# A change to a kernel

A Trainium2 kernel in raw Bass. Each change is traced through the code before it is run; then its result is given, and at the end why.

## The inputs

From the reference program:

~~~python
kernel_name = 'mk_macaron_d1_jaxref_r4_acb5e0'
_drawn_inputs = setup_inputs
def setup_inputs(seed: int=0):
    np.random.seed(seed)
    _w = jnp.asarray
    def _L0_attn_setup():
        import jax, jax.numpy as jnp
        import numpy as np
        B, S, D, H = (2, 512, 256, 16)
        DK = D // H
        NEG = -65504.0
        key = jax.random.key(seed)
        ks = jax.random.split(key, 5)
        scale = 1.0 / np.sqrt(D)
        return {'x': jax.random.normal(ks[0], (B, S, D), dtype=jnp.float32), 'W_q': jax.random.normal(ks[1], (D, D), dtype=jnp.float32) * scale, 'W_k': jax.random.normal(ks[2], (D, D), dtype=jnp.float32) * scale, 'W_v': jax.random.normal(ks[3], (D, D), dtype=jnp.float32) * scale, 'W_o': jax.random.normal(ks[4], (D, D), dtype=jnp.float32) * scale}
    _L0_attn_in = _L0_attn_setup()
    def _L0_ffn_setup():
        import jax, jax.numpy as jnp
        import numpy as np
        B, S, D = (4, 1024, 256)
        H = 1024
        RH = 256
        E = 16
        K = 2
        NS = 1
        def _swiglu(x, w1, w2, w3):
            return jax.nn.silu(x @ w1) * (x @ w2) @ w3
        key = jax.random.key(seed)
        ks = jax.random.split(key, 9)
        s = 0.02
        return {'x': jax.random.normal(ks[0], (B, S, D), dtype=jnp.float32), 'router_w': jax.random.normal(ks[1], (D, E), dtype=jnp.float32) * s, 'expert_bias': jnp.zeros((E,), dtype=jnp.float32), 'shared_w1': jax.random.normal(ks[2], (NS, D, H), dtype=jnp.float32) * s, 'shared_w2': jax.random.normal(ks[3], (NS, D, H), dtype=jnp.float32) * s, 'shared_w3': jax.random.normal(ks[4], (NS, H, D), dtype=jnp.float32) * s, 'routed_w1': jax.random.normal(ks[5], (E, D, RH), dtype=jnp.float32) * s, 'routed_w2': jax.random.normal(ks[6], (E, D, RH), dtype=jnp.float32) * s, 'routed_w3': jax.random.normal(ks[7], (E, RH, D), dtype=jnp.float32) * s}
    _L0_ffn_in = _L0_ffn_setup()
    _d = {'L0_attn_x': _L0_attn_in['x'], 'L0_attn_W_q': _L0_attn_in['W_q'], 'L0_attn_W_k': _L0_attn_in['W_k'], 'L0_attn_W_v': _L0_attn_in['W_v'], 'L0_attn_W_o': _L0_attn_in['W_o'], 'L0_ffn_router_w': _L0_ffn_in['router_w'], 'L0_ffn_expert_bias': _L0_ffn_in['expert_bias'], 'L0_ffn_shared_w1': _L0_ffn_in['shared_w1'], 'L0_ffn_shared_w2': _L0_ffn_in['shared_w2'], 'L0_ffn_shared_w3': _L0_ffn_in['shared_w3'], 'L0_ffn_routed_w1': _L0_ffn_in['routed_w1'], 'L0_ffn_routed_w2': _L0_ffn_in['routed_w2'], 'L0_ffn_routed_w3': _L0_ffn_in['routed_w3']}
    _x0 = _d['L0_attn_x']
    _d['L0_attn_x'] = jax.random.normal(jax.random.fold_in(jax.random.key(seed), 1), (8, 512, 256), dtype=_x0.dtype)
    del _x0
    return _d
def setup_inputs(seed=0):
    import zlib
    import numpy as np
    out = dict(_drawn_inputs(seed))
    spreads = {'L0_ffn_expert_bias': (0.0, 0.54)}
    factors = {'L0_ffn_router_w': 5.86,
     'L0_ffn_routed_w1': 4.339,
     'L0_ffn_routed_w2': 4.295,
     'L0_ffn_routed_w3': 4.292}
    for name, (base, spread) in spreads.items():
        noise = np.random.default_rng([zlib.crc32(name.encode()), seed]).standard_normal(out[name].shape)
        drawn = base * np.exp(spread * noise) if base else spread * noise
        out[name] = jnp.asarray(drawn.astype(out[name].dtype))
    for name, factor in factors.items():
        out[name] = (out[name] * factor).astype(out[name].dtype)
    return out
~~~

## The kernel

This version passes the check below. Parts that the changes do not touch are left out, as marked.

~~~python
import math
from contextlib import ExitStack
import concourse.bass as bass
from concourse import mybir
P = 128
F32 = mybir.dt.float32
F32R = mybir.dt.float32r
BF16 = mybir.dt.bfloat16
I32 = mybir.dt.int32
U32 = mybir.dt.uint32
ALU = mybir.AluOpType
ACT = mybir.ActivationFunctionType
AX = mybir.AxisListType
CT = 4
CHUNK = CT * P
EPS = 1e-5
TOPK = 2
class Shapes:
    def __init__(self, x, router_w, shared_w1, routed_w1):
        self.B, self.S, self.D = x.shape
# ... lines 21 to 30 left out
        self.NB = -(-most // 4) * 4
# ... lines 32 to 43 left out
def setup(nc, z, g, dram):
    with ExitStack() as ctx:
# ... lines 46 to 51 left out
        def _(pool):
# ... lines 53 to 58 left out
            done(nc.gpsimd.affine_select(out=g.ident[:], in_=g.ident[:], compare_op=ALU.not_equal, fill=1.0,
                                         base=0, pattern=[[-1, P]], channel_multiplier=1))
            done(nc.gpsimd.memset(g.before[:], 1.0))
            done(nc.gpsimd.affine_select(out=g.before[:], in_=g.before[:], compare_op=ALU.is_gt, fill=0.0,
                                         base=0, pattern=[[1, P]], channel_multiplier=-1))
            done(nc.gpsimd.memset(g.ones[:], 1.0))
            done(nc.gpsimd.memset(g.zero[:], 0.0))
# ... lines 66 to 68 left out
            done(nc.gpsimd.iota(g.blk_i[:], pattern=[[1, z.NB]], base=0, channel_multiplier=0))
# ... lines 70 to 74 left out
        def _(sp):
# ... lines 76 to 80 left out
            load(g.rw[:], dram.router_w.rearrange("(k p) e -> p k e", p=P))
            load(g.bias[:], dram.expert_bias.rearrange("(o e) -> o e", o=1).to_broadcast([P, E]))
            sp.wait_ge(loaded, n)
def norm_first(nc, z, g, dram, x_src):
    with ExitStack() as ctx:
# ... lines 86 to 108 left out
        def _(sp):
# ... lines 110 to 113 left out
            def store(c, c2, u, more):
                sp.wait_ge(normed, c + 1)
                sp.sem_inc(g.held, 1)
                sp.dma_start(dram.xn[bass.ds(c * CHUNK, CHUNK), :].rearrange("(t p) d -> p t d", p=P), xn[:, u]
# ... lines 118 to 124 left out
                sp.dma_start(dram.xnT[:, :, bass.ds(c * CHUNK, CHUNK)], xnT[:, u]).then_inc(xn_out[u], 16)
# ... lines 126 to 228 left out
def feed_forward(nc, z, g, dram, tag, x_src, fill, out):
    KD, KR, E, NT, RH = z.KD, z.KR, z.E, z.NT, z.RH
    TE = NT * E
    NB, NC = z.NB, z.NC
    BEHIND = NC - 3
    with ExitStack() as ctx:
# ... lines 235 to 254 left out
        hparts = m.sb("hparts", [P, 2, 2, CHUNK], F32R)
# ... lines 256 to 261 left out
        bexp = m.sb("bexp", [1, NB])
        bexp_i = m.sb("bexp_i", [1, NB], I32)
        slot_f = m.sb("slot_f", [P, NT, TOPK])
        xq = m.sb("xq", [P, 4, CT // 2, z.D])
        bcmp = early([NB, E])[0:1]
        xs = rawx[:].rearrange("p k (s d) -> p (k s) d", d=z.D)
# ... lines 268 to 310 left out
        xs_ld = m.sems("xs_ld", 4)
# ... lines 312 to 316 left out
        th_done = m.sem("th_done")
        hT_ev = m.sem("hT_ev")
        dn_done = m.sem("dn_done")
        y_done = m.sem("y_done")
        y_st = m.sems("y_st", 4)
        acc_ld = m.sems("acc_ld", 2)
        y_ld = m.sems("y_ld", GS)
        mid = m.sem("mid")
        summed = m.sem("summed")
        out_st = m.sems("out_st", 2)
        block = ctx.enter_context(nc.Block())
        LAST = NB + 1
        def steps(eng, body):
            for r in range(4):
                body(0, r, lambda lag, n=r: 0 <= n - lag < NB)
            assert (NB // 4 - 2) % 3 == 0
            with eng.Fori(0, (NB // 4 - 2) // 3) as turn:
                for part in range(3):
                    for r in range(4):
                        body(turn * 3 + (part + 1), r, lambda lag: True)
            for n in range(NB - 4, LAST + 1):
                body(n // 4, n % 4, lambda lag, n=n: 0 <= n - lag < NB)
        def chunks_before(eng, body):
            for c in range(BEHIND):
                body(c, c // 2, c % 2, c == 0, False)
        def chunks_behind(eng, body):
            for c in range(BEHIND, NC):
                body(c, c // 2, c % 2, c == BEHIND, c == NC - 1)
        HALF = z.SH // 2
        cols = [(w, h) for h in range(2) for w in range(2)]
        PIECES = ([(raw12[:, :, w, h * HALF:(h + 1) * HALF], sw12[:, :, :, w, h * HALF:(h + 1) * HALF])
                   for w, h in cols]
                  + [(raw3[:, h * (z.JS // 2):(h + 1) * (z.JS // 2)], sw3[:, :, h * (z.JS // 2):(h + 1) * (z.JS // 2)])
                     for h in range(2)])
        @block.sync
        def _(sp):
            def load_x(c):
                sp.dma_start(rawx[:], dram.xnT[:, :, bass.ds(c * CHUNK, CHUNK)]).then_inc(rawx_ld, 16)
            def load_res(c, u):
                sp.dma_start(xr[:, u], x_src[bass.ds(c * CHUNK, CHUNK), :].rearrange("(t p) d -> p t d", p=P)
                             ).then_inc(xr_ld[u], 16)
            def store(c, u):
                sp.wait_ge(sh_done, c * 4 + 8)
                sp.sem_inc(g.held, 1)
                sp.dma_start(dram.sh[bass.ds(c * CHUNK, CHUNK), :].rearrange("(t p) d -> p t d", p=P), xr[:, u]
                             ).then_inc(sh_st[u], 16)
            load_x(0)
            wsrc = [w.rearrange("(k p) n -> p k n", p=P) for w in (dram.shared_w1, dram.shared_w2, dram.shared_w3)]
            for i, (w, h) in enumerate(cols):
                sp.dma_start(PIECES[i][0], wsrc[w][:, :, h * HALF:(h + 1) * HALF]).then_inc(sw_in[i], 16)
            for h in range(2):
                sp.dma_start(PIECES[4 + h][0], wsrc[2][:, h * (z.JS // 2):(h + 1) * (z.JS // 2), :]
                             ).then_inc(sw_in[4 + h], 16)
            load_res(0, 0)
            load_res(1, 1)
            sp.wait_ge(x_lo, 1)
            load_x(1)
            PER = E // (BEHIND - 1)
            assert PER * (BEHIND - 1) == E
            def load_expert(e):
                for dst, src in ((ew12[:, e, :, 0:RH], dram.routed_w1), (ew12[:, e, :, RH:], dram.routed_w2),
                                 (ew3[:, e], dram.routed_w3)):
                    sp.dma_start(dst, src[e].rearrange("(k p) n -> p k n", p=P)).then_inc(ew_in, 16)
            def fetch(q, r):
                sp.wait_ge(tx_done, q * 4 + r + 1)
                sp.sem_inc(g.held, 1)
                sp.dma_start(xs[:, r], dram.xs[bass.ds(q * (4 * P) + r * P, P), :]).then_inc(xs_ld[r], 16)
            def put(q, r):
                sp.wait_ge(y_done, q * 4 + r + 3)
                sp.sem_inc(g.held, 1)
                sp.dma_start(dram.ys[bass.ds(q * (4 * P) + r * P, P), :], yr[:, r]).then_inc(y_st[r], 16)
            for c in range(2, BEHIND + 1):
                sp.wait_ge(x_lo, c)
                load_x(c)
                if c == 2:
                    sp.wait_ge(weighed, 1)
                    sp.wait_ge(w_lo, 4)
                for e in range((c - 2) * PER, (c - 1) * PER):
                    load_expert(e)
                store(c - 2, c % 2)
                if c < BEHIND:
                    sp.wait_ge(sh_st[c % 2], c // 2 * 16)
                    load_res(c, c % 2)
            sp.wait_ge(x_lo, BEHIND + 1)
            sp.wait_ge(all_scat, 1)
            for r in range(4):
                fetch(0, r)
            store(BEHIND - 1, (BEHIND - 1) % 2)
            with sp.Fori(0, NB // 4 - 1) as q:
                for r in range(4):
                    fetch(q + 1, r)
                    put(q, r)
            for r in range(4):
                put(NB // 4 - 1, r)
            sp.wait_ge(tx_done, NB + 4)
            load_x(BEHIND + 1)
            for i in range(NC - BEHIND):
                sp.dma_start(xb[:, i], x_src[bass.ds((BEHIND + i) * CHUNK, CHUNK), :].rearrange("(t p) d -> p t d", p=P)
                             ).then_inc(xb_ld[i], 16)
            for u in range(2):
                sp.wait_ge(sh_st[u], 16 * ((BEHIND + 1 - u) // 2))
            def load_acc(c, u):
                sp.dma_start(acc[:, u], dram.sh[bass.ds(c * CHUNK, CHUNK), :].rearrange("(t p) d -> p t d", p=P)
                             ).then_inc(acc_ld[u], 16)
            def store_out(c, u, src):
                sp.dma_start(out[bass.ds(c * CHUNK, CHUNK), :].rearrange("(t p) d -> p t d", p=P), src
                             ).then_inc(out_st[u], 16)
            load_acc(0, 0)
            load_acc(1, 1)
            sp.wait_ge(x_lo, BEHIND + 2)
            load_x(BEHIND + 2)
            for c in range(BEHIND):
                sp.wait_ge(summed, c + 1)
                store_out(c, c % 2, acc[:, c % 2])
                if c + 2 < BEHIND:
                    sp.wait_ge(out_st[c % 2], c // 2 * 16 + 16)
                    load_acc(c + 2, c % 2)
            for c in range(BEHIND, NC):
                sp.wait_ge(summed, c + 1)
                sp.wait_ge(sh_done, c * CT + CT + 4)
                store_out(c, c % 2, xb[:, c - BEHIND])
            for r in range(4):
                sp.wait_ge(y_st[r], 16 * (NB // 4 + 1))
            for u in range(2):
                sp.wait_ge(out_st[u], 16 * (NC // 2))
        @block.gpsimd
        def _(pool):
            for i, (raw, parts) in enumerate(PIECES[2:]):
                pool.wait_ge(w_hi, i + 3)
                nc.gpsimd.tensor_tensor(parts[:, 1], raw, parts[:, 0], ALU.subtract).then_inc(w_lo, 1)
            HT = CT // 2
            NH = NT // HT
            def load(h):
                pool.dma_start(xq[:, h % 4], dram.xn[bass.ds(h * HT * P, HT * P), :].rearrange("(t p) d -> p t d", p=P)
                               ).then_inc(xq_ld[h % 4], 16)
            def send(h):
                pool.wait_ge(xq_ld[h % 4], 16 * (h // 4 + 1))
                pool.sem_inc(g.held, 1)
                for t in range(HT):
                    for k in range(TOPK):
                        at = TOPK * (h * HT + t) + k
                        nc.gpsimd.indirect_dma_start(
                            dram.xs, bass.IndirectOffsetOnAxis(ap=g.slot[:, at:at + 1], axis=0),
                            xq[:, h % 4, t, :], None).then_inc(scat[h % 4], 16)
            per = 16 * HT * TOPK
            for h in range(4):
                load(h)
            if fill:
                pool.wait_ge(g.filled, 16 * (NB // 8))
                pool.sem_inc(g.held, 1)
            pool.wait_ge(placed, 1)
            pool.sem_inc(g.held, 1)
            for h in range(NH):
                send(h)
                if h >= 1 and h + 3 < NH:
                    pool.wait_ge(scat[(h - 1) % 4], per * ((h - 1) // 4 + 1))
                    load(h + 3)
            for s in range(4):
                pool.wait_ge(scat[s], per * (NH // 4))
            pool.sem_inc(all_scat, 1)
            def gather(c):
                if c >= GS:
                    pool.wait_ge(summed, c - (GS - 1))
                    pool.sem_inc(g.held, 1)
                for t in range(CT):
                    for k in range(TOPK):
                        at = TOPK * (c * CT + t) + k
                        nc.gpsimd.indirect_dma_start(
                            yg[:, c % GS, t, k, :], None, dram.ys,
                            bass.IndirectOffsetOnAxis(ap=g.slot[:, at:at + 1], axis=0)
                        ).then_inc(y_ld[c % GS], 16)
            for r in range(4):
                pool.wait_ge(y_st[r], 16 * (NB // 4 + 1))
                pool.sem_inc(g.held, 1)
            for c in range(NC):
                gather(c)
        @block.scalar
        def _(act):
            def split_x(c, u):
                act.wait_ge(rawx_ld, c * 16 + 16)
                nc.scalar.copy(xparts[:, u, 0], rawx[:]).then_inc(x_hi, 1)
            nc.scalar.activation(score.rearrange("p t e -> p (t e)"), g.logits[:], ACT.Sigmoid).then_inc(scored, 1)
            split_x(0, 0)
            for i, (raw, parts) in enumerate(PIECES):
                act.wait_ge(sw_in[i], 16)
                nc.scalar.copy(parts[:, 0], raw).then_inc(w_hi, 1)
            if fill:
                for b0 in range(0, NB, 8):
                    act.dma_start(dram.xs[b0 * P:(b0 + 8) * P, :].rearrange("(b p) d -> p b d", p=P),
                                  g.zero[:].rearrange("p (o d) -> p o d", o=1).to_broadcast([P, 8, z.D])
                                  ).then_inc(g.filled, 16)
            def chunk(c, c2, u, fresh, last):
                for j in range(z.JS):
                    n = c * z.JS + j
                    act.wait_ge(a_done, n + 1)
                    nc.scalar.activation(sil[:, j % 2, :], psA[j % 2][:, :], ACT.Silu).then_inc(s_done, 1)
                    act.wait_ge(h_done, n + 3)
                    nc.scalar.copy(hparts[:, j % 2, 0], hid[:, j % 2]).then_inc(h_hi, 1)
                    if j == 2 and not last:
                        split_x(c + 1, 1 - u)
            chunks_before(act, chunk)
            act.sem_inc(xT_ev, 1)
            def step(q, r, has):
                i = q * 4 + r
                if has(0):
                    act.wait_ge(rup_done, i + 3)
                    nc.scalar.activation(silr[:, r % 2, :], rUp[r % 2][:, 0:RH], ACT.Silu).then_inc(rs_done, 1)
                if has(-1):
                    evacuate(i + 1, (r + 1) % 2)
            def evacuate(i, s):
                act.wait_ge(tx_done, i + 5)
                act.wait_ge(rup_done, i + 1)
                nc.scalar.copy(xsT[:, s, :], rTx[:, 0:KD * P]).then_inc(xT_ev, 1)
            evacuate(0, 0)
            steps(act, step)
            chunks_behind(act, chunk)
        @block.vector
        def _(dve):
            dve.sem_inc(h_done, 2)
            dve.sem_inc(sh_done, 4)
            n = [0]
            def link(ins):
                n[0] += 1
                ins.then_inc(rt, 1)
                dve.wait_ge(rt, n[0])
            v = nc.vector
            over_t = lambda a: a.rearrange("p (o e) -> p o e", o=1).to_broadcast([P, NT, E])
            over_e = lambda a: a.rearrange("p (t o) -> p t o", o=1).to_broadcast([P, NT, E])
            def low_x(u, c):
                dve.wait_ge(x_hi, c + 1)
                v.tensor_tensor(xparts[:, u, 1], rawx[:], xparts[:, u, 0], ALU.subtract).then_inc(x_lo, 1)
            def largest(k):
                link(v.tensor_reduce(top[:, k, :], sel, AX.X, ALU.max))
                link(v.tensor_tensor(tmp, sel, over_e(top[:, k, :]), ALU.is_equal))
            def first_of(k, one):
                link(v.tensor_tensor(tmp, tmp, over_t(g.rev[:]), ALU.mult))
                link(v.tensor_reduce(top[:, 2 + k, :], tmp, AX.X, ALU.max))
                link(v.tensor_tensor(one, over_t(g.rev[:]), over_e(top[:, 2 + k, :]), ALU.is_equal))
            def biased():
                dve.wait_ge(scored, 1)
                link(v.tensor_tensor(sel, score, over_t(g.bias[:]), ALU.add))
                largest(0)
            def without_first():
                link(v.scalar_tensor_tensor(sel, one1, -3.0e38, sel, ALU.mult, ALU.add))
                largest(1)
            def second():
                first_of(1, one2)
                link(v.tensor_tensor(both[:], one1, one2, ALU.add))
                dve.sem_inc(picked, 1)
            def gates(k, one):
                link(v.tensor_tensor(tmp, score, one, ALU.mult))
                link(v.tensor_reduce(top[:, 4 + k, :], tmp, AX.X, ALU.add))
                link(v.tensor_scalar(g.gate[:, :, k], top[:, 4 + k, :], 0.5, None, ALU.mult))
            def tile_counts():
                dve.wait_ge(ranked, 1)
                link(v.tensor_copy(count, psC[:, :].rearrange("p (t e) -> p e t", e=E)))
                link(v.tensor_tensor_scan(upto.rearrange("p e t -> p (e t)"), g.keep[:].rearrange("p e t -> p (e t)"),
                                          count.rearrange("p e t -> p (e t)"), 0.0, ALU.mult, ALU.add))
            def expert_blocks():
                link(v.tensor_scalar(small[:, 0, :], upto[:, :, NT - 1], float(P - 1), None, ALU.add))
                link(v.tensor_copy(small_i[:, 0, :], small[:, 0, :]))
                link(v.tensor_single_scalar(small_i[:, 1, :], small_i[:, 0, :], int(math.log2(P)),
                                            ALU.logical_shift_right))
                link(v.tensor_copy(small[:, 1, :], small_i[:, 1, :]))
                link(v.memset(small[:, 2, :], 1.0))
                link(v.tensor_tensor_scan(small[:, 3, :], small[:, 2, :], small[:, 1, :], 0.0, ALU.mult, ALU.add))
                link(v.tensor_tensor(small[:, 4, :], small[:, 3, :], small[:, 1, :], ALU.subtract))
                link(v.tensor_scalar(small[:, 5, :], small[:, 4, :], float(P), None, ALU.mult))
            def ranks():
                link(v.tensor_tensor(upto, upto, count, ALU.subtract))
                link(v.tensor_tensor(upto, upto, small[:, 5, :].rearrange("p (e o) -> p e o", o=1)
                                     .to_broadcast([P, E, NT]), ALU.add))
                link(v.tensor_tensor(sel, psR[:, :].rearrange("p (t e) -> p t e", e=E),
                                     upto.rearrange("p e t -> p t e"), ALU.add))
# ... lines 591 to 596 left out
            def block_experts():
                link(v.tensor_tensor(bcmp, small[0:1, 3, :].rearrange("p (o e) -> p o e", o=1).to_broadcast([1, NB, E]),
                                     g.blk[0:1, :].rearrange("p (b o) -> p b o", o=1).to_broadcast([1, NB, E]),
# ... lines 600 to 640 left out
            def chunk(c, c2, u, fresh, last):
                for j in range(z.JS):
# ... lines 643 to 647 left out
                    v.tensor_tensor(hparts[:, j % 2, 1], hid[:, j % 2], hparts[:, j % 2, 0], ALU.subtract
# ... lines 649 to 708 left out
        def _(pe):
# ... lines 710 to 731 left out
            def down(c, j, first):
# ... lines 733 to 736 left out
                for t in range(CT):
                    if j == 0 and t % 2 == 0:
                        pe.wait_ge(sh_done, c * CT + t + 2)
                    for wp in range(2):
                        pe.matmul(psO[t], hparts[:, j % 2, 0, t * P:(t + 1) * P], sw3[:, wp, j, :],
                                  start=(j == 0 and wp == 0 and t % 2 == 0), stop=False, skip_group_check=True)
                pe.wait_ge(h_lo, n + 1)
                for t in range(CT):
                    ins = pe.matmul(psO[t], hparts[:, j % 2, 1, t * P:(t + 1) * P], sw3[:, 0, j, :],
# ... lines 746 to 764 left out
            def turn_x(q, r):
                i = q * 4 + r
                pe.wait_ge(xs_ld[r], q * 16 + 16)
                pe.wait_ge(xT_ev, i + 1)
                for k in range(KD):
                    ins = pe.transpose(rTx[:, k * P:(k + 1) * P], xs[:, r, k * P:(k + 1) * P], g.ident[:, :])
# ... lines 771 to 807 left out
            pe.wait_ge(rh_done, NB + 2)
            pe.wait_ge(xT_ev, NB + 1)
            pe.wait_ge(hT_ev, NB + 1)
            pe.wait_ge(y_done, NB + 2)
# ... lines 812 to 815 left out
def residents(nc, z, ctx):
# ... lines 817 to 819 left out
    g.filled = m.sem("filled")
    g.zero = m.sb("zero", [P, z.D])
# ... lines 822 to 824 left out
    g.before = m.sb("before", [P, P], BF16)
# ... lines 826 to 830 left out
    g.blk_i = m.sb("blk_i", [P, z.NB], I32)
    g.blk = m.sb("blk", [P, z.NB])
# ... lines 833 to 837 left out
def scratch(nc, z):
# ... lines 839 to 844 left out
    d.xs = nc.dram_tensor("rows_by_slot", [z.NB * P, z.D], F32).ap()
    d.ys = nc.dram_tensor("outputs_by_slot", [z.NB * P, z.D], F32).ap()
    return d
def attention(nc, z, g, dram):
    KD, E, D = z.KD, z.E, z.D
# ... lines 850 to 863 left out
    with ExitStack() as ctx:
# ... lines 865 to 905 left out
        filled = m.sem("filled")
# ... lines 907 to 1000 left out
        def _(sp):
# ... lines 1002 to 1004 left out
            def load_x1(c, c2, u, first):
                if not first:
                    hold(normed1, c - 1)
                sp.dma_start(x1[:, u], rows(dram.x1, c)).then_inc(x1_ld[u], 16)
            def load_res(c, c2, u, first):
# ... lines 1010 to 1012 left out
                sp.dma_start(xres[:], rows(dram.x1, c)).then_inc(xr_ld, 16)
            def store_x2(c):
                hold(var2, c + 1)
                sp.dma_start(rows(dram.x2, c), xres[:]).then_inc(x2_st, 16)
                hold(normed2, c + 1)
                sp.dma_start(rows(dram.xn, c), xn2[:]).then_inc(xn2_st, 16)
            def store_x2T(c, done):
                hold(g_free, done)
                sp.dma_start(dram.xnT[:, :, bass.ds(c * CHUNK, CHUNK)], xnT2[:]).then_inc(xnT2_st, 16)
            def first():
                load_x1(0, 0, 0, True)
                for i, w in enumerate((dram.W_q, dram.W_k, dram.W_v)):
                    sp.dma_start(wraw[:, :, i * D:(i + 1) * D], w.rearrange("(k p) n -> p k n", p=P)).then_inc(w_in, 16)
                sp.dma_start(wo[:], dram.W_o.rearrange("(k p) n -> p k n", p=P)).then_inc(w_in, 16)
# ... lines 1027 to 1044 left out
        def _(pool):
            p = nc.gpsimd
            def cut(G, ki):
# ... lines 1048 to 1050 left out
                p.affine_select(out=pT[:, s:s + HG, 0:P], in_=pT[:, s:s + HG, 0:P], compare_op=ALU.is_ge, fill=0.0,
# ... lines 1052 to 1070 left out
            def constants():
                done(p.memset(identb[:], 0.0))
                done(p.affine_select(out=identb[:], in_=identb[:], compare_op=ALU.not_equal, fill=1.0,
                                     base=0, pattern=[[-1, P]], channel_multiplier=1))
                done(p.memset(maskq[:], 0.0))
                done(p.affine_select(out=maskq[:], in_=maskq[:], compare_op=ALU.is_ge, fill=MASK,
# ... lines 1077 to 1102 left out
        def _(act):
# ... lines 1104 to 1127 left out
            def high(G, gr, waited):
                act.wait_ge(g_free, waited)
                s = gr % 2
                for part, i, step in ((q4, 0, 1), (k4, 1, 2)):
                    dst = (part[:, s].rearrange("p t h (s d) -> p (t h) s d", d=DK))[:, :, 0:1 + step:step, :]
                    src = qk[:, i, gr].rearrange("p t (h o d) -> p (t h) o d", o=1, d=DK)
                    ins = s_.copy(dst, src.to_broadcast([P, UG, 2, DK]))
# ... lines 1135 to 1138 left out
            def first():
# ... lines 1140 to 1142 left out
                act.wait_ge(filled, 5)
# ... lines 1144 to 1188 left out
        def _(dve):
# ... lines 1190 to 1194 left out
            v.memset(va[:], 0.0).then_inc(filled, 1)
            v.memset(q4[:].bitcast(F32), 0.0).then_inc(filled, 1)
            v.memset(k4[:].bitcast(F32), 0.0).then_inc(filled, 1)
            dve.wait_ge(filled, 3)
            v.memset(va[:, :, :, :, DK], 1.0).then_inc(filled, 1)
            v.memset(k4[:, :, :, :, 3 * DK].bitcast(F32), 1.0).then_inc(filled, 1)
# ... lines 1201 to 1232 left out
            def divide(G, gr, i):
# ... lines 1234 to 1237 left out
                for t in range(CT):
                    ins = v.tensor_tensor(attn[:, t, gr * HG * DK:(gr + 1) * HG * DK].rearrange("p (h d) -> p h d", d=DK),
                                          o[:, t, :, 0:DK],
                                          rec[:, t, :].rearrange("p (h o) -> p h o", o=1).to_broadcast([P, HG, DK]),
# ... lines 1242 to 1455 left out
def macaron_kernel(nc, x, W_q, W_k, W_v, W_o, router_w, expert_bias, shared_w1, shared_w2, shared_w3,
# ... lines 1457 to 1459 left out
    dram = scratch(nc, z)
    dram.router_w, dram.expert_bias = router_w, expert_bias
    dram.shared_w1, dram.shared_w2, dram.shared_w3 = shared_w1[0], shared_w2[0], shared_w3[0]
    dram.routed_w1, dram.routed_w2, dram.routed_w3 = routed_w1, routed_w2, routed_w3
    dram.W_q, dram.W_k, dram.W_v, dram.W_o = W_q, W_k, W_v, W_o
    x_flat = x.rearrange("b s d -> (b s) d")
    with ExitStack() as ctx:
        g = residents(nc, z, ctx)
        with nc.cleanup_on_exit():
            setup(nc, z, g, dram)
            norm_first(nc, z, g, dram, x_flat)
            feed_forward(nc, z, g, dram, "f1_", x_flat, True, dram.x1)
        attention(nc, z, g, dram)
        feed_forward(nc, z, g, dram, "f2_", dram.x2, False, out.rearrange("b s d -> (b s) d"))
# ... lines 1474 to 1493 left out
~~~

## The check

Each version is built for the chip and then run in the instruction-level simulator with its race detector on. The run must end, and the outputs must be finite and agree with the reference within bounds. A version can fail by a data race, a semaphore race, a deadlock, NaN or inf, wrong values, a read of memory that it has not written, or a refusal by the build. The simulator fills memory that was never written with NaN and refuses most reads of bytes that still belong to an earlier tile.

## Change 1, to the kernel above

~~~diff
--- before.py
+++ after.py
@@ -397,6 +397,7 @@
                 if c < BEHIND:
                     sp.wait_ge(sh_st[c % 2], c // 2 * 16)
                     load_res(c, c % 2)
+            sp.dma_start(hparts[0:16,0,0,:].bitcast(F32), hparts[16:32,0,1,:].bitcast(F32)).then_inc(xs_ld[0],16)
             sp.wait_ge(x_lo, BEHIND + 1)
             sp.wait_ge(all_scat, 1)
             for r in range(4):
~~~

### Trace

1. One hunk, one added line in the sync block of `feed_forward`, after the loop `for c in range(2, BEHIND + 1)` and before `sp.wait_ge(x_lo, BEHIND + 1)`. It issues a DMA on the SP queue: destination `hparts[0:16,0,0,:]`, source `hparts[16:32,0,1,:]`, both viewed as F32, and it increments `xs_ld[0]` by 16. Buffers: `hparts` slot 0, high and low parts. Semaphore: `xs_ld[0]`.

2. Shapes. `hparts = m.sb("hparts", [P, 2, 2, CHUNK], F32R)` with CHUNK = 512. Each side is 16 partitions by 512 four-byte elements, 2 KiB per partition. Partition comes from dim 0 on both sides. The dtypes match after the bitcast, so no cast falls on the SP queue, and both ends are SBUF. The same `.bitcast(F32)` form appears on `q4[:]` in attention. Operands are legal.

3. Sizes. x is (8, 512, 256), so 4096 rows, NC = 8 chunks, BEHIND = 5. The loop runs c = 2..5. Its last trip, c = 5, calls `store(3, 1)`, which begins `sp.wait_ge(sh_done, 3 * 4 + 8)` = 20. The vector engine opens with `dve.sem_inc(sh_done, 4)`, so 20 means 16 tile outputs: chunks 0 to 3 have been evacuated. The new DMA is issued after that, with no wait of its own.

4. Who uses `hparts` slot 0 then? The scalar engine, in `chunk(4,...)`, the last of `chunks_before`: `nc.scalar.copy(hparts[:, j % 2, 0], hid[:, j % 2]).then_inc(h_hi, 1)` for even j. Vector: `v.tensor_tensor(hparts[:, j % 2, 1], hid[:, j % 2], hparts[:, j % 2, 0], ALU.subtract`. The tensor engine reads both parts in `down`. With z.SH = 1024, JS is 8 if it counts 128-wide pieces, so slot 0 is rewritten at j = 0, 2, 4, 6 of chunk 4.

5. Is chunk 4 ordered before the DMA? SP has waited only on `sh_done` 20, `x_lo`, `sh_st` and weight semaphores. `x_lo` up to 5 was waited at c = 5, which is a split of chunk 4's input, not its hidden work. `store(BEHIND - 1, ...)`, which waits for chunk 4's `sh_done`, comes later, after the fetches. So nothing before the DMA covers all of chunk 4's hidden writes or reads.

6. Is chunk 4 ordered after the DMA? A writer would need a wait that proves this DMA complete, such as one on `xs_ld[0]`. The scalar copy waits `h_done`, n + 3, and `a_done`; the printed vector subtraction sits among h semaphores. The printed user of `xs_ld` is `turn_x`: `pe.wait_ge(xs_ld[r], q * 16 + 16)`, routed work after the shared chunks. Nothing in chunk 4 waits for this DMA. The DMA writes partitions 0 to 15 of the high part while ScalarE writes it and TensorE reads it; its read of the low part on partitions 16 to 31 crosses VectorE's write. That pair is unordered on both sides.

7. Could chunk 4 nevertheless be held back? Its start depends on `sw_in`, `rawx` and `psO` evacuation, all of which progress without SP after `load_x(4)`. `down` may be software-pipelined so that chunk 4's j = 0 is already in `hparts` when chunk 3's last output lands; either way the rest of chunk 4 overlaps the roughly 2 µs that the Trainium skill gives as a DMA's fixed cost.

8. The semaphore. `fetch(0, 0)` then issues `dma_start(xs[:, 0], ...)` with `then_inc(xs_ld[0], 16)`. `turn_x(0, 0)` waits `xs_ld[0]` ≥ 16. That value may now come from the new DMA, or from a mix of increments of both. The Trainium skill's DMA page says two DMAs in flight on one semaphore let a wait pass before the data has landed. The wait for 16 can be met by the wrong increment, so TensorE can transpose `xs` slot 0 before block 0 landed. Later trips stay one load ahead: `turn_x(q, 0)` needs q*16 + 16, with (q + 2)*16 eventually present, so no hang arises.

9. Which comes first? SP passes `x_lo` ≥ 6 and `all_scat` before `fetch(0, 0)`. `all_scat` follows all 4096-row scatters, long after the new DMA has completed. So at the time of the fetch `xs_ld[0]` is likely already 16, and `turn_x(0, 0)` reads `xs` early or unwritten. The `hparts` conflict occurs earlier, while chunk 4 is being computed, and does not depend on the routed phase.

10. Forecast: two faults. The `hparts` access in step 6 is unordered on every schedule and falls in the shared phase, ahead of any wait on `xs_ld[0]`; the semaphore fault of step 8 follows later. A data race is expected to be reported first.

Verdict before the run: it fails with a data race (chance of passing: 2 in 100).

### Result

The version failed with a data race.

~~~text
RaceCondition: Single-core race (core 0)
WRITE(f1_hparts) without proper synchronization with prior op READ(f1_hparts) which is PE instruction #924, but this WRITE is only synchronized with PE instructions through #910. The current op is SDMA packets on HWDGE queue of SP (qSPDynamicHW) engines 0,1,2,3,4,5,6,7,8,9,10,11,12,13,14,15 (#95 on engine 0).
Prior Instruction I-3529 :  PE Matmult out=[dt.float32@f1_bank4_set:[[512, 128], [1, 256]]] in=[dt.float32r@f1_sw3_set+2048:[[4096, 128], [1, 256]], dt.float32r@f1_hparts_set:[[2048, 128], [1, 128]]] start_tensor_calc=False stop_tensor_calc=False tile_size=(128, 128) tile_position=(0, 0) 
Current Instruction I-703 :  SP DMACopy out=[dt.float32@f1_hparts_set:[[2048, 16], [1, 512]]] in=[dt.float32@f1_hparts_set+33280:[[2048, 16], [1, 512]]] queue=qSPDynamicHW mode=Copy oob_is_err=True cce_op=AluOpType.bypass single_packet=False ant_dge_precooked=False  update:S[f1_xs_ld0]+=16
~~~

## Trying a fix

Step 6 found this: the added DMA I-703 writes `f1_hparts` beside the unwaited read by PE #924, I-3529; its wait reaches only #910. Step 8 names the second fault, `xs_ld[0]`. The copy needs an idle `hparts`, finished fetches and its own completion wait; the block's tail supplies all.

~~~diff
--- before.py
+++ after.py
@@ -398,5 +398,4 @@
                     sp.wait_ge(sh_st[c % 2], c // 2 * 16)
                     load_res(c, c % 2)
-            sp.dma_start(hparts[0:16,0,0,:].bitcast(F32), hparts[16:32,0,1,:].bitcast(F32)).then_inc(xs_ld[0],16)
             sp.wait_ge(x_lo, BEHIND + 1)
             sp.wait_ge(all_scat, 1)
@@ -439,4 +438,6 @@
             for r in range(4):
                 sp.wait_ge(y_st[r], 16 * (NB // 4 + 1))
+            sp.dma_start(hparts[0:16,0,0,:].bitcast(F32), hparts[16:32,0,1,:].bitcast(F32)).then_inc(xs_ld[0],16)
+            sp.wait_ge(xs_ld[0], 16 * (NB // 4 + 1))
             for u in range(2):
                 sp.wait_ge(out_st[u], 16 * (NC // 2))
~~~

At the tail SP has waited for `sh_done` 36, the initial 4 plus 32 tile outputs, so the shared uses of `hparts` are over. The NB // 4 fetches of slot 0 and their transposes are also over, so the increment completes 16 * (NB // 4 + 1), which SP awaits. The remaining risk is a left-out later use of `hparts` or a different final count; both look unlikely. Chance of passing: 91 in 100.

The patched version passed the check.

The run confirms that the moved copy and its wait pass together; neither was tried alone, and the patched version was not run on a chip. The patch cures the fault. It gives up the copy's place in the shared phase: the copy now waits for the whole block's work, and no printed line reads the copied bytes after it. After `store(BEHIND - 1, ...)`, a semaphore of its own, awaited before the fetch loop, would likely serve too; left-out uses of `hparts` leave that open.

## Why change 1 failed

The deciding rule is the race detector's: a write must be ordered after every earlier read of its bytes. Before the change SP did not touch `hparts`. Its printed writers of slot 0 were ScalarE's copy, behind `act.wait_ge(h_done, n + 3)`, and VectorE's subtraction, whose waits are left out.

On a chip, not run, the DMA can replace high parts with low parts before chunk 4's matmuls read them, since the engines are unsynchronized.

The trace in hindsight. The forecast was right. Steps 3, 5 and 6 decided it.

Step 7's "all of which progress without SP after `load_x(4)`" holds for chunk 4's start but not for the rest of it: at j = 2, `split_x(5, ...)` waits `rawx_ld` for 5 * 16 + 16 = 96, the sixth load, `load_x(5)`. SP issues that before the new DMA, so the race stands.

Step 9 is false in "or unwritten": `xs` is a view of `rawx`, so the early bytes would be chunk 5's input. Its "long after the new DMA has completed" is a guess: no printed wait orders Pool's scatters after the copy.

The message settles JS as 8, since the `sw3` row of 4096 is 2 * 8 * 256. Step 7's pipelining was a guess on left-out lines. Step 8's second fault on `xs_ld[0]` was not reached, and no run showed it alone. The patched version lacks it: the copy's increment comes after SP's `sp.wait_ge(tx_done, NB + 4)`, when the transposes that wait for `xs_ld[0]` are over.

To carry over. When a DMA is added between existing loops, work out which chunk the issuing engine's last completed waits cover, and check that every other engine's later use of the same slot is ordered with it. Check too whether its semaphore already counts another transfer.
